# A change to a kernel

A Trainium2 kernel in Tile for eight cores. Each change is traced through the code before it is run; then its result is given, and at the end why.

## The inputs

From the reference program:

~~~python
kernel_name = 'mk_adj_resnorm_d1_adj_r2_f5d0a5'
_drawn_inputs = setup_float32
def setup_float32(seed: int=0):
    np.random.seed(seed)
    _w = jnp.asarray
    def _rec_inputs():
        import jax
        import jax.numpy as jnp
        _gk = jax.random.key(0)
        x = 7.22e-05 + 1 * jax.random.normal(jax.random.fold_in(_gk, 1), (8, 2048, 128), jnp.float32)
        _a = jax.random.bernoulli(jax.random.fold_in(_gk, 2), 0.00195312, (2048, 2048))
        _a = jnp.logical_or(_a, jnp.swapaxes(_a, -1, -2))
        _a = jnp.logical_or(_a, jnp.eye(2048, dtype=bool))
        _af = _a.astype(jnp.float32)
        _af = _af * jax.random.uniform(jax.random.fold_in(_gk, 3), (2048, 2048), jnp.float32, 0.05, 0.119748)
        adj = _af
        return (x, adj)
    x, adj = _rec_inputs()
    def _L0_gnn_setup():
        import jax, jax.numpy as jnp
        import numpy as np
        B, N, F_IN, F_OUT = (8, 2048, 128, 128)
        key = jax.random.key(0)
        k1, k2, k3 = jax.random.split(key, 3)
        H = jax.random.normal(k1, (B, N, F_IN), dtype=jnp.float32)
        W = jax.random.normal(k2, (F_IN, F_OUT), dtype=jnp.float32) * (1.0 / np.sqrt(F_IN))
        A = jax.random.normal(k3, (N, N), dtype=jnp.float32) * (1.414 * np.sqrt(2.0 / (N + N)))
        return {'H': H, 'W': W, 'A': A}
    _L0_gnn_all = _L0_gnn_setup()
    _L0_gnn_in = {k: v for k, v in _L0_gnn_all.items() if k in ('W',)}
    del _L0_gnn_all
    return {'x': x, 'adj': adj, 'L0_gnn_W': _L0_gnn_in['W']}
def setup_float32(seed=0):
    import zlib
    import numpy as np
    out = dict(_drawn_inputs(seed))
    spreads = {}
    factors = {}
    for name, (base, spread) in spreads.items():
        noise = np.random.default_rng([zlib.crc32(name.encode()), seed]).standard_normal(out[name].shape)
        drawn = base * np.exp(spread * noise) if base else spread * noise
        out[name] = jnp.asarray(drawn.astype(out[name].dtype))
    for name, factor in factors.items():
        out[name] = (out[name] * factor).astype(out[name].dtype)
    return out
def setup_inputs():
    return {k: jnp.asarray(v).astype(jnp.bfloat16) for k, v in setup_float32(0).items()}
~~~

## The kernel

This version passes the check below.

~~~python
from concourse import bass, mybir
from concourse.libnrt import (
    CoreAddress,
    get_dma_mask_from_physical,
    logical_to_physical_core_id,
)
from concourse.masks import make_identity
BF = mybir.dt.bfloat16
F32 = mybir.dt.float32
ACT = mybir.ActivationFunctionType
ALU = mybir.AluOpType
AX = mybir.AxisListType
ET = mybir.EngineType
P, K, NB, B, F, J = 128, 16, 256, 8, 128, 2
EPS = 1e-5
FMAX = 3.4028234663852886e38
PARTS = [[(0, 4)], [(4, 8)], [(8, 12), (12, 16)]]
KP = [(c[0][0], c[-1][1]) for c in PARTS]
LAST = len(PARTS) - 1
ON_ACT = [[0, 1], [4, 7], [8, 9, 12, 13]]
def input_shard_spec():
    return {}
def kernel(tc, ins, outs):
    nc = tc.nc
    x, adj, w = ins["x"], ins["adj"], ins["L0_gnn_W"]
    out = outs[0]
    groups = [list(range(8))]
    sync_dep = mybir.DependencyInfo(mybir.DependencyClass.Sync, mybir.DependencyReason.DATA)
    nosync_dep = mybir.DependencyInfo(mybir.DependencyClass.NoSync, mybir.DependencyReason.DATA)
    with (
        tc.sbuf_pool(name="sb", bufs=1) as sb,
        tc.sbuf_pool(name="wk", bufs=3) as wk,
        tc.psum_pool(name="pz", bufs=1) as pz,
        tc.psum_pool(name="po", bufs=4) as po,
    ):
        dall = [sb.tile([P, 8, k1 - k0], F32, name=f"dall{i}") for i, (k0, k1) in enumerate(KP)]
        cuts = [[(1, 8)]] * (B - 1) + [[(1, 4), (4, 8)]]
        recv = [[sb.tile([P, r1 - r0, J * F], BF, name=f"recv{b}_{r0}") for r0, r1 in cuts[b]] for b in range(B)]
        with (
            tc.collective(
                replica_groups=groups,
                shared_outs=[d[:] for d in dall] + [r[:] for rr in recv for r in rr],
                sems=len(KP) + 1 + B,
            ) as cc,
            tc.manual_schedule(engines={ET.PE, ET.SP, ET.DVE, ET.Activation, ET.Pool}),
        ):
            osem = cc.sems[len(KP) :]
            ones = sb.tile([P, NB], BF, name="ones")
            nc.vector.memset(ones[:], 1.0)
            pid = {eng: eng.partition_id() for eng in (nc.vector, nc.scalar, nc.gpsimd)}
            nc.scalar.preload_act_table(ACT.Sqrt)
            def mrows(i):
                return slice(KP[i][0] * P, KP[i][1] * P)
            arow = [[sb.tile([P, (k1 - k0) * P], BF, name=f"arow{i}{j}") for j in range(J)] for i, (k0, k1) in enumerate(KP)]
            acol = [[sb.tile([P, k1 - k0, NB], BF, name=f"acol{k0}") for k0, k1 in ch] for ch in PARTS]
            def load_rows(i, n0, js=range(J)):
                for j in js:
                    nc.sync.dma_start(out=arow[i][j][:], in_=adj[n0 + j * P : n0 + j * P + P, mrows(i)])
            def load_cols(i, n0):
                kb, ke = KP[i]
                cols = adj[mrows(i), n0 : n0 + NB].rearrange("(j p e) n -> j p e n", p=P, e=J)
                for j in range((ke - kb) // J):
                    t = acol[i][j // 2]
                    yield nc.sync.dma_start(out=t[:, j % 2 * J : j % 2 * J + J], in_=cols[j])
            xall = [sb.tile([P, K * F], BF, name=f"x{b}") for b in range(B)]
            xt = [[xall[b][:, kb * F : ke * F].rearrange("p (k f) -> p k f", f=F) for b in range(B)] for kb, ke in KP]
            def load_x(i, b):
                kb, ke = KP[i]
                return nc.sync.dma_start(
                    out=xall[b][:, kb * F : ke * F].rearrange("p (j c) -> p j c", c=J * F),
                    in_=x[b, mrows(i), :].rearrange("(j p e) f -> p j (e f)", p=P, e=J),
                )
            wt = sb.tile([P, F], BF, name="wt")
            behind0, behind1, behind2 = [], [], []
            for arm in tc.SwitchCoreId([ET.SP], n=512):
                n0 = (arm.logical % 8) * NB
                load_rows(0, n0)
                list(load_cols(0, n0))
                load_rows(1, n0)
                list(load_cols(1, n0))
                load_rows(2, n0, [0])
                load_x(0, 0)
            behind0.append(load_x(0, 1))
            for arm in tc.SwitchCoreId([ET.SP], n=512):
                n0 = (arm.logical % 8) * NB
                c2 = load_cols(2, n0)
                load_rows(2, n0, [1])
                load_x(0, 2)
                next(c2)
                next(c2)
                load_x(0, 3)
                behind1.append(load_x(0, 4))
                load_x(0, 5)
                next(c2)
                load_x(0, 6)
                list(c2)
            for b in range(5):
                load_x(1, b)
            nc.sync.dma_start(out=wt[:], in_=w[:, :])
            behind2.append(load_x(2, 0))
            for b in range(1, 4):
                load_x(2, b)
            load_x(2, 4)
            load_x(1, 5)
            load_x(1, 6)
            for i, b in [(2, 5), (0, 7), (1, 7), (2, 6)]:
                load_x(i, b)
            behind_stats = {(1, 1): []}
            for arm in tc.SwitchCoreId([ET.SP], n=512):
                ld = load_x(2, 7)
                if arm.logical % 8:
                    behind_stats[1, 1].append(ld)
            ident = sb.tile([P, P], BF, name="ident")
            make_identity(nc, ident[:])
            pick = sb.tile([P, J, K], F32, name="pick")
            nc.gpsimd.memset(pick[:], 0.0)
            for arm in tc.SwitchCoreId([ET.Pool], n=512):
                for e in range(J):
                    k = arm.logical % 8 * J + e
                    nc.gpsimd.memset(pick[:, e, k : k + 1], 1.0)
            def warm(n):
                t = po.tile([P, 512], F32, name="warm", tag="o")
                for _ in range(n):
                    nc.tensor.matmul(
                        t[:, 0:NB], lhsT=ones[:, 0:P], rhs=ones[:], start=True, stop=True, skip_group_check=True
                    )
            zz = [pz.tile([P, 2, NB], F32, name=f"zz{i}") for i in range(4)]
            S, G = [None] * K, [None] * K
            dpart = [sb.tile([P, k1 - k0], F32, name=f"dpart{i}") for i, (k0, k1) in enumerate(KP)]
            def transposes(i):
                kb, ke = KP[i]
                tp = [po.tile([P, 4, NB], BF, name=f"tp{k0}", tag="o") for k0, _ in PARTS[i]]
                yield tp
                for j in range(J):
                    for t, (k0, k1) in zip(tp, PARTS[i]):
                        for k in range(k0, k1):
                            nc.tensor.transpose(
                                t[:, k - k0, j * P : (j + 1) * P],
                                arow[i][j][:, (k - k % 2 - kb) * P + k % 2 : (k - k % 2 - kb + 2) * P : 2],
                                ident[:],
                            )
                    yield
            def add_half(t, c, raw, a):
                return nc.vector.tensor_tensor(
                    out=raw[:, a : a + 2], in0=t[:, a : a + 2], in1=c[:, a : a + 2], op=ALU.add
                )
            def relu_sums(i, k0, k1, raw):
                first = last = head = None
                for k in range(k0, k1):
                    S[k] = stile[k // 4][:, k % 4]
                    acc = dpart[i][:, k - KP[i][0] : k - KP[i][0] + 1]
                    if k in ON_ACT[i]:
                        head = nc.scalar.activation(out=S[k], in_=raw[:, k % 4], func=ACT.Relu, accum_out=acc)
                    else:
                        last = nc.vector.tensor_scalar(
                            out=S[k], in0=raw[:, k % 4], scalar1=0.0, scalar2=None, op0=ALU.max, op1=ALU.add,
                            accum_out=acc,
                        )
                        first = first or last
                return first, head
            stile = [sb.tile([P, 4, NB], BF, name=f"S{g}") for g in range(K // 4)]
            def new_raw():
                return wk.tile([P, 4, NB], BF, name="raw")
            def exchange(i):
                inc = cc.remote_dma_broadcast_einops(
                    dall[i][:], dpart[i][:], remote_sem=cc.sems[i], repeat="R p f -> S p R f"
                )
                cc.wait_inc(cc.sems[i], inc, acquire=[dall[i][:]])
            dg_all = sb.tile([P, K], F32, name="dg_all")
            dgs = [dg_all[:, kb:ke] for kb, ke in KP]
            drs = [sb.tile([P, ke - kb], F32, name=f"dr{i}") for i, (kb, ke) in enumerate(KP)]
            dn = sb.tile([P, J], F32, name="dn")
            dds = [sb.tile([P, ke - kb], F32, name=f"dd{i}") for i, (kb, ke) in enumerate(KP)]
            def scale_sum(i):
                nc.vector.tensor_reduce(
                    out=dgs[i], in_=dall[i][:].rearrange("p r k -> p k r"), axis=AX.X, op=ALU.add
                )
            def scale_root(i):
                dg = dgs[i]
                nc.vector.scalar_tensor_tensor(
                    out=dg, in0=dg, scalar=0.0, in1=dg, op0=ALU.is_le, op1=ALU.add
                )
                nc.scalar.sqrt(drs[i][:], dg)
            def scale_head(i):
                nc.vector.reciprocal(dds[i][:], drs[i][:])
            def scale_tail(i, ks):
                last = None
                for k in ks:
                    G[k] = sb.tile([P, NB], BF, name=f"G{k}")
                    dd = dds[i][:, k - KP[i][0] : k - KP[i][0] + 1]
                    if k in (7, 15):
                        nc.gpsimd.tensor_scalar(out=G[k][:], in0=S[k], scalar1=dd, scalar2=None, op0=ALU.mult)
                    elif k in (2, 5, 10, 13):
                        nc.scalar.activation(out=G[k][:], in_=S[k], func=ACT.Copy, scale=dd)
                    else:
                        last = nc.vector.tensor_scalar(out=G[k][:], in0=S[k], scalar1=dd, scalar2=None, op0=ALU.mult)
                return last
            def gemm(i, b, ks=None):
                kb, ke = KP[i]
                z = zz[b % 4][:, b // 4]
                for k in ks or range(kb, ke):
                    nc.tensor.matmul(
                        z, lhsT=xt[i][b][:, k - kb], rhs=G[k][:], start=k == 0 and b < 4, stop=False,
                        skip_group_check=True,
                    )
            def half_gemm(e, k0, k1):
                for i, (kb, ke) in enumerate(KP):
                    for k in range(max(k0, kb), min(k1, ke)):
                        nc.tensor.matmul(
                            zl[e], lhsT=xt[i][B - 1][:, k - kb], rhs=G[k][:, e::2], start=False, stop=False,
                            skip_group_check=True,
                        )
            if True:
                warm(10)
                t0 = transposes(0)
                tp0 = next(t0)
                list(t0)
                warm(6)
                raw = new_raw()
                add_half(tp0[0], acol[0][0], raw, 0)
                add_half(tp0[0], acol[0][0], raw, 2)
                _, gate = relu_sums(0, 0, 1, raw)
                relu_sums(0, 1, 4, raw)
                for ld in behind0:
                    tc.add_manual_dep(ld.ins, gate.ins.name, sync_dep, reason="loads behind the exchange")
                exchange(0)
                t1 = transposes(1)
                tp1 = next(t1)
                list(t1)
                raw = new_raw()
                add_half(tp1[0], acol[1][0], raw, 0)
                scale_sum(0)
                scale_root(0)
                add_half(tp1[0], acol[1][0], raw, 2)
                scale_head(0)
                gate = scale_tail(0, range(4))
                relu_sums(1, 4, 8, raw)
                for ld in behind1:
                    tc.add_manual_dep(ld.ins, gate.ins.name, sync_dep, reason="loads behind the exchange")
                exchange(1)
                warm(5)
                t2 = transposes(2)
                tp2 = next(t2)
                next(t2)
                warm(3)
                for b in range(3):
                    gemm(0, b)
                list(t2)
                gemm(0, 3)
                for b in range(4, B - 1):
                    gemm(0, b)
                raws = [new_raw() for _ in tp2]
                add_half(tp2[0], acol[2][0], raws[0], 0)
                scale_sum(1)
                add_half(tp2[0], acol[2][0], raws[0], 2)
                relu_sums(2, 8, 9, raws[0])
                scale_root(1)
                relu_sums(2, 9, 12, raws[0])
                scale_head(1)
                scale_tail(1, (4, 5, 7, 6))
                add_half(tp2[1], acol[2][1], raws[1], 0)
                gate = add_half(tp2[1], acol[2][1], raws[1], 2)
                relu_sums(2, 12, 16, raws[1])
                for ld in behind2:
                    tc.add_manual_dep(ld.ins, gate.ins.name, sync_dep, reason="loads behind the exchange")
                exchange(2)
                for b in range(3):
                    gemm(1, b)
                scale_sum(2)
                scale_root(2)
                gemm(1, 3)
                gemm(1, 4, range(4, 6))
                gemm(1, 4, range(6, 8))
                zl = [None, zz[3][:, 1, 0:P]]
                scale_head(2)
                scale_tail(2, range(8, 11))
                junk = sb.tile([P, J, K], F32, name="junk")
                for e in range(J):
                    nc.vector.scalar_tensor_tensor(
                        out=junk[:, e], in0=dg_all[:], scalar=1.0, in1=pick[:, e], op0=ALU.mult, op1=ALU.mult,
                        accum_out=dn[:, e : e + 1],
                    )
                scale_tail(2, range(11, 15))
                dns = sb.tile([P, J], F32, name="dns")
                nc.scalar.sqrt(dns[:], dn[:])
                scale_tail(2, range(15, 16))
                epsd = sb.tile([P, J], F32, name="epsd")
                xs = [sb.tile([P, J * F], BF, name=f"xs{b}") for b in range(B)]
                def own_x(eng, b, e):
                    return xall[b][:, bass.ds(pid[eng] * (J * F) + e * F, F)]
                def neg_own(eng, b):
                    for e in range(J):
                        eng.tensor_scalar(
                            out=xs[b][:, e * F : (e + 1) * F], in0=own_x(eng, b, e), scalar1=dns[:, e : e + 1],
                            scalar2=-1.0, op0=ALU.mult, op1=ALU.mult,
                        )
                neg_own(nc.vector, 0)
                nc.vector.tensor_scalar(out=epsd[:], in0=dn[:], scalar1=EPS, scalar2=None, op0=ALU.mult)
                neg_own(nc.vector, 1)
                for b in (2, 3):
                    neg_own(nc.gpsimd, b)
                ndns = sb.tile([P, J], F32, name="ndns")
                nc.vector.tensor_scalar(out=ndns[:], in0=dns[:], scalar1=-1.0, scalar2=None, op0=ALU.mult)
                def neg_own_on_act(b, es):
                    for e in es:
                        nc.scalar.activation(
                            out=xs[b][:, e * F : (e + 1) * F], in_=own_x(nc.scalar, b, e), func=ACT.Copy,
                            scale=ndns[:, e : e + 1],
                        )
            def ship(done):
                for arm in tc.SwitchCoreId([ET.Pool, ET.SP], n=512):
                    base = arm.logical - arm.logical % 8
                    rank = arm.logical % 8
                    phys0 = logical_to_physical_core_id(base, arm.node_id_4)
                    me = arm.pa.phys % 128
                    mask = get_dma_mask_from_physical(me, phys0)
                    dsts = [out[b].rearrange("(r q e) o -> q r (e o)", r=8, e=J) for b in range(B)]
                    own = [rows[0].ob[:] for rows in done[:-1]] + [oblast[:]]
                    def finish_own(b):
                        done[b][0].normalise_on_pool()
                        if rank == 0:
                            nc.sync.dma_start(out=dsts[b][:, 0], in_=own[b])
                    finish_own(0)
                    for b, rows in enumerate(done):
                        if rank == 0 and b + 1 < B:
                            finish_own(b + 1)
                        elif rank and b:
                            finish_own(b)
                        if len(rows) == 1:
                            parts = [(rows[0].ob[:], slice(0, J * F))]
                        else:
                            parts = [(r.ob, slice(e * F, (e + 1) * F)) for e, r in enumerate(rows)]
                        for h, (r0, r1) in enumerate(cuts[b]):
                            sem = osem[b + h]
                            if r0 <= rank < r1:
                                for o_ap, r_sl in parts:
                                    cc.remote_dma(
                                        recv[b][h][:, rank - r0, r_sl], o_ap, remote_sem=sem,
                                        pid=CoreAddress.from_physical(phys0).pnc, routing_id=arm.pa.rid,
                                        dma_engine_mask=mask,
                                    )
                            if rank == 0:
                                count = 0
                                for r_ in range(r0, r1):
                                    src = logical_to_physical_core_id(base + r_, arm.node_id_4)
                                    count += len(parts) * bin(get_dma_mask_from_physical(src, me)).count("1")
                                cc.wait_inc(sem, count, acquire=[recv[b][h][:]])
                                nc.sync.dma_start(out=dsts[b][:, r0:r1], in_=recv[b][h][:])
            oblast = sb.tile([P, J * F], BF, name="oblast")
            class Rows:
                def __init__(self, b, z, es):
                    self.b, self.es, self.ne = b, es, len(es)
                    self.y = wk.tile([P, NB], BF, name="y")[:, 0 : P * self.ne]
                    nc.scalar.mul(self.y, z, -1.0)
                def scores(self):
                    b, es, ne = self.b, self.es, self.ne
                    o = po.tile([P, 4, F], F32, name="o", tag="o")
                    for i in range(ne):
                        nc.tensor.matmul(
                            o[:, i], lhsT=self.y[:, i::ne], rhs=wt[:], start=True, stop=True, skip_group_check=True
                        )
                    self.u = sb.tile([P, ne, F], F32, name=f"u{b}_{es[0]}")
                    nc.vector.scalar_tensor_tensor(
                        out=self.u[:, 0:ne], in0=o[:, 0:ne], scalar=0.0,
                        in1=xs[b][:, es[0] * F : (es[-1] + 1) * F].rearrange("p (e f) -> p e f", f=F),
                        op0=ALU.max, op1=ALU.subtract,
                    )
                def stats(self):
                    self.st = [wk.tile([P, 6], F32, name=f"st{i}") for i in range(self.ne)]
                    for i in range(self.ne):
                        gate = nc.vector.bn_stats(out=self.st[i][:], in_=self.u[:, i])
                        for ld in behind_stats.get((self.b, i), []):
                            tc.add_manual_dep(ld.ins, gate.ins.name, sync_dep, reason="loads behind the sends")
                def aggregate(self):
                    self.mv = wk.tile([P, J, 2], F32, name="mv")
                    for i in range(self.ne):
                        nc.vector.bn_aggr(out=self.mv[:, i], in_=self.st[i][:])
                    if self.ne == J:
                        self.nm = sb.tile([P, J], F32, name=f"nm{self.b}")
                        nc.vector.tensor_scalar(
                            out=self.nm[:], in0=self.mv[:, :, 0], scalar1=-1.0, scalar2=None, op0=ALU.mult
                        )
                def roots(self):
                    self.sd = wk.tile([P, J], F32, name="sd")
                    for i, e in enumerate(self.es):
                        nc.scalar.activation(
                            out=self.sd[:, i : i + 1], in_=self.mv[:, i, 1:2], func=ACT.Sqrt, bias=epsd[:, e : e + 1]
                        )
                def reciprocals(self):
                    self.rs = sb.tile([P, J], F32, name=f"rs{self.b}_{self.es[0]}")
                    self.done = nc.vector.reciprocal(self.rs[:, 0 : self.ne], self.sd[:, 0 : self.ne])
                def normalise(self):
                    ne, u, mv, rs = self.ne, self.u, self.mv, self.rs
                    if ne == J:
                        ob = self.ob = sb.tile([P, J * F], BF, name=f"ob{self.b}")
                    else:
                        ob = self.ob = oblast[:, self.es[0] * F : (self.es[0] + 1) * F]
                    self.on_pool = [] if ne == 1 else [0, 1] if self.b < 5 else [1]
                    if 0 not in self.on_pool:
                        self.done = nc.vector.tensor_scalar(
                            out=ob[:, 0:F], in0=u[:, 0], scalar1=mv[:, 0, 0:1], scalar2=rs[:, 0:1],
                            op0=ALU.subtract, op1=ALU.mult,
                        )
                def normalise_on_pool(self):
                    for e in self.on_pool:
                        nc.gpsimd.tensor_scalar(
                            out=self.ob[:, e * F : (e + 1) * F], in0=self.u[:, e], scalar1=self.nm[:, e : e + 1],
                            scalar2=self.rs[:, e : e + 1], op0=ALU.add, op1=ALU.mult,
                        )
            done_rows = [[] for _ in range(B)]
            def step(prev, b, z, es):
                cur = Rows(b, z, es)
                done_rows[b].append(cur)
                if b in (2, 3, 4):
                    neg_own_on_act(b + 2, [0])
                if prev:
                    prev.roots()
                if b in (2, 3, 4):
                    neg_own_on_act(b + 2, [1])
                elif b == 5:
                    neg_own_on_act(b + 2, [0, 1])
                cur.scores()
                if prev:
                    prev.reciprocals()
                if b == 1:
                    prev.normalise()
                cur.stats()
                if b > 1:
                    prev.normalise()
                cur.aggregate()
                return cur
            kb, ke = KP[LAST]
            prev = None
            def add_own(b):
                for e in range(J):
                    nc.tensor.matmul(
                        zz[b % 4][:, b // 4, e::2], lhsT=xs[b][:, e * F : (e + 1) * F], rhs=ident[:],
                        start=False, stop=e == J - 1, skip_group_check=True,
                    )
            def rows_of(b, prev):
                return step(prev, b, zz[b % 4][:, b // 4], [0, 1])
            for b in range(B - 1):
                if b >= 5:
                    gemm(1, b)
                order = [8, 9, 10, 11, 13, 15, 12, 14] if b == 0 else list(range(kb, ke))
                first = {5: 2, 6: 1}.get(b, 5)
                gemm(LAST, b, order[:first])
                if b:
                    prev = rows_of(b - 1, prev)
                gemm(LAST, b, order[first:])
                add_own(b)
            b = B - 1
            def half_own(e, start, stop):
                nc.tensor.matmul(
                    zl[e], lhsT=xs[b][:, e * F : (e + 1) * F], rhs=ident[:], start=start, stop=stop,
                    skip_group_check=True,
                )
            zl[0] = po.tile([P, 512], F32, name="zl0", tag="o")[:, 0:P]
            half_own(0, True, False)
            half_gemm(0, 0, 10)
            r5, r6 = prev, Rows(b - 1, zz[(b - 1) % 4][:, (b - 1) // 4], [0, 1])
            r5.roots()
            r5.reciprocals()
            r6.scores()
            r5.normalise()
            r6.stats()
            r6.aggregate()
            half_gemm(0, 10, K)
            half_gemm(1, 0, 12)
            first = Rows(b, zl[0], [0])
            r6.roots()
            first.scores()
            half_gemm(1, 12, K)
            half_own(1, False, True)
            last = Rows(b, zl[1], [1])
            r6.reciprocals()
            first.stats()
            r6.normalise()
            first.aggregate()
            last.scores()
            first.roots()
            last.stats()
            first.reciprocals()
            last.aggregate()
            first.normalise()
            last.roots()
            last.reciprocals()
            last.normalise()
            done_rows[b - 1].append(r6)
            done_rows[b] += [first, last]
            ship(done_rows)
~~~

## The check

Each version is built for the chip and then run in the instruction-level simulator with its race detector on. The run must end, and the outputs must be finite and agree with the reference within bounds. A version can fail by a data race, a semaphore race, a deadlock, NaN or inf, wrong values, a read of memory that it has not written, or a refusal by the build. The simulator fills memory that was never written with NaN and refuses most reads of bytes that still belong to an earlier tile. Tile gives a tile its slot at its first write; tiles of one tag take their slots in the order in which the code first writes them, while other ready work may be reordered; a deadlock over slots is found when the kernel is built.

## Change 1, to the kernel above

~~~diff
--- before.py
+++ after.py
@@ -56,12 +56,13 @@
             def load_rows(i, n0, js=range(J)):
                 for j in js:
                     nc.sync.dma_start(out=arow[i][j][:], in_=adj[n0 + j * P : n0 + j * P + P, mrows(i)])
-            def load_cols(i, n0):
+            def load_cols(i, n0, js=None):
                 kb, ke = KP[i]
                 cols = adj[mrows(i), n0 : n0 + NB].rearrange("(j p e) n -> j p e n", p=P, e=J)
-                for j in range((ke - kb) // J):
+                for j in js or range((ke - kb) // J):
                     t = acol[i][j // 2]
-                    yield nc.sync.dma_start(out=t[:, j % 2 * J : j % 2 * J + J], in_=cols[j])
+                    queue = nc.scalar if i < 2 and j else nc.sync
+                    yield queue.dma_start(out=t[:, j % 2 * J : j % 2 * J + J], in_=cols[j])
             xall = [sb.tile([P, K * F], BF, name=f"x{b}") for b in range(B)]
             xt = [[xall[b][:, kb * F : ke * F].rearrange("p (k f) -> p k f", f=F) for b in range(B)] for kb, ke in KP]
             def load_x(i, b):
@@ -71,15 +72,17 @@
                     in_=x[b, mrows(i), :].rearrange("(j p e) f -> p j (e f)", p=P, e=J),
                 )
             wt = sb.tile([P, F], BF, name="wt")
-            behind0, behind1, behind2 = [], [], []
-            for arm in tc.SwitchCoreId([ET.SP], n=512):
+            behind0, behind1, behind2, behind_rows0 = [], [], [], []
+            for arm in tc.SwitchCoreId([ET.SP, ET.Activation], n=512):
                 n0 = (arm.logical % 8) * NB
                 load_rows(0, n0)
                 list(load_cols(0, n0))
                 load_rows(1, n0)
-                list(load_cols(1, n0))
+                list(load_cols(1, n0, [0]))
                 load_rows(2, n0, [0])
                 load_x(0, 0)
+            for arm in tc.SwitchCoreId([ET.Activation], n=512):
+                behind_rows0 += load_cols(1, (arm.logical % 8) * NB, [1])
             behind0.append(load_x(0, 1))
             for arm in tc.SwitchCoreId([ET.SP], n=512):
                 n0 = (arm.logical % 8) * NB
@@ -134,12 +137,12 @@
                 for j in range(J):
                     for t, (k0, k1) in zip(tp, PARTS[i]):
                         for k in range(k0, k1):
-                            nc.tensor.transpose(
+                            tr = nc.tensor.transpose(
                                 t[:, k - k0, j * P : (j + 1) * P],
                                 arow[i][j][:, (k - k % 2 - kb) * P + k % 2 : (k - k % 2 - kb + 2) * P : 2],
                                 ident[:],
                             )
-                    yield
+                    yield tr
             def add_half(t, c, raw, a):
                 return nc.vector.tensor_tensor(
                     out=raw[:, a : a + 2], in0=t[:, a : a + 2], in1=c[:, a : a + 2], op=ALU.add
@@ -214,6 +217,9 @@
                 warm(10)
                 t0 = transposes(0)
                 tp0 = next(t0)
+                gate = next(t0)
+                for ld in behind_rows0:
+                    tc.add_manual_dep(ld.ins, gate.ins.name, sync_dep, reason="loads in the order of their use")
                 list(t0)
                 warm(6)
                 raw = new_raw()
~~~

### Trace

1. The hunks in order.
 - `load_cols` gains `js` and a queue choice. It touches the `acol` tiles, and DMAs are now also issued by the Scalar queue.
 - The lists gain `behind_rows0`. The first switch now covers SP and Activation, and group 1's column load is cut to `[0]`.
 - A new Activation-only switch issues group 1's `j=1` and collects the handles.
 - `transposes` yields its last transpose, `tr`, after each `j`.
 - The main sequence takes a second `next(t0)` as `gate` and adds sync dependencies from the collected loads to it.

2. `for j in js or range((ke - kb) // J)`: are all column pieces still written once?
 - Group 0: `js=None`, (4-0)//2 = 2, so j = 0, 1. Both go to `acol[0][0]`, at slots 0:2 and 2:4.
 - Group 1: `[0]` writes `acol[1][0][:, 0:2]` in the first switch. `[1]` writes `[:, 2:4]` in the new one. Both lists are non-empty and therefore truthy.
 - Group 2: `js=None`, (16-8)//2 = 4, so j = 0..3. j = 0, 1 go to `acol[2][0]`, and j = 2, 3 to `acol[2][1]`.
 The source is `cols[j]`, indexed by the same j. Every slot has one writer, and coverage equals the earlier version's.

3. Queues: `queue = nc.scalar if i < 2 and j else nc.sync`. Group 0 j=0 is SP and j=1 is Scalar. Group 1 j=0 is SP and j=1 is Scalar. Group 2 is SP throughout because `i < 2` is false.
 Does any switch issue on an engine it does not name? The first switch names SP and Activation and uses both. The new one names Activation and issues only `[1]`, a Scalar DMA. The later SP switch calls `load_cols(2, n0)`, which is SP only. The engine sets match.
 Legality: the load is bf16 to bf16, with no cast or accumulate. The Trainium skill's DMA page says plain DMAs may be issued from SP or ACT as HWDGE, so the Scalar queue is legal. The destination has 128 partitions in dim 0, so partition addressing is unchanged.

4. Is the generator consumed inside the arm? `behind_rows0 += load_cols(1, (arm.logical % 8) * NB, [1])` extends the list by iterating the generator at once. The DMA is therefore traced in the arm, and its handle is appended per arm.
 For rank 0 n0 is 0, for rank 3 it is 768, and for rank 7 it is 1792. The column slice ends at 2048 at most, which is within `adj`. Nothing is left unissued.

5. The readers. `add_half(tp0[0], acol[0][0], raw, 0)` reads slots 0:2, from SP's DMA. `add_half(tp0[0], acol[0][0], raw, 2)` reads slots 2:4, now from the Scalar DMA. Group 1 is the same with `acol[1][0]`.
 The two queues are not ordered with one another, and the DMA page says only a full completion count proves landing. What orders DVE after the Scalar DMA? The accesses are through tiles with Tile's dependency records, so the read after write receives a wait on that DMA's own completion. `tc.manual_schedule` fixes engine order and the code shows no hand-written wait for the old SP loads either, so data waits come from the tracked tiles. The halves are disjoint, so no write-write order is needed between the queues. No unordered access appears.

6. Does `tr` exist, and is the gate the intended instruction? `tp0 = next(t0)` returns the tile list. `gate = next(t0)` runs j=0: four transposes, k = 0..3, from `arow[0][0]`, and yields the k=3 one. `list(t0)` runs j=1 and ends.
 For group 2, `next(t2)` twice and then `list(t2)` give the same sequence as before. For group 1, `list(t1)` merely discards handles. `gate` is rebound later by `_, gate = relu_sums(0, 0, 1, raw)`, after the new loop has used it. The PE instruction order is unchanged, as are the `tp0` slot and the banks. `gate.ins.name` assumes the transpose returns a handle as the Vector builders do; the printed lines do not show that return value.

7. Deadlock question: the Scalar DMA of group 1 j=1 is early in ACT's order and now waits for a PE instruction. Does that PE instruction need anything ACT does later?
 ACT order: `preload_act_table`, the group 0 j=1 DMA (no wait), the group 1 j=1 DMA (waits for gate), then relu k=0 and the rest.
 PE order up to the gate: `warm(10)` needs `ones` (DVE memset). Transposes k=0..3 need `ident` and `arow[0][0]`. `ident` comes from `make_identity(nc, ident[:])`, whose body is not printed; it stands just ahead of Pool lines. `arow[0][0]` is SP's first load.
 PSUM tag "o" has four slots. The `warm` tile takes one and `tp0` another, so neither waits for a release. None of these depends on an ACT instruction behind the DMA, barring the unseen body of `make_identity`.

8. Do SP's own gates close a ring through ACT? `behind0` holds `load_x(0, 1)`, which waits for the ACT relu of k=0. That relu waits for ACT to pass the gated DMA and for DVE's `add_half`, which needs `acol[0][0]` (j=0 from SP, j=1 from ACT, both issued earlier) and the j=1 transposes (`arow[0][1]`, SP's second load).
 Everything required precedes `load_x(0, 1)` on SP. The SP loads ahead of it (`load_rows(1)`, column half 0, `load_rows(2, n0, [0])`, `load_x(0, 0)`) have no gate.
 Group 1's second `add_half` on DVE waits for the gated DMA, which waits for PE's j=0. It comes after group 0's adds and relu sums in DVE order. `exchange(1)` comes later still. The wait graph is a line.

9. Had the gated DMA been inside the joint SP and Activation switch, SP might have been held with it as a unit. It is in an Activation-only switch, after the joint one, so only ACT waits. The joint arms contain no waits on later work. Could SP's `load_x(0, 1)` be held by the ACT-only switch? Not as part of that block, since it is on another engine, not named there; it waits through the relu of k=0, as in step 8.

10. Is a dependency from an instruction inside an arm to a later-traced gate expressible? `behind_stats[1, 1].append(ld)` has exactly that form: an SP load in an arm, tied later to a `bn_stats` by `add_manual_dep`. The direction of the arguments is also that of `behind0`, whose stated reason is loads behind the exchange. The new case differs in the engine and in that every arm contributes a load, so all arms have the same DMA count and the same wait.

11. Semaphores: the DMA page warns that two DMAs in flight sharing a semaphore can satisfy a wait early. Tile allots the DMA completion semaphores; no printed line assigns one here. If one were shared between an SP DMA and the gated Scalar DMA, the required order would follow the schedule order, and step 8 leaves no reverse path to make a ring. `cc.sems` counts and the receive counts in `ship` are untouched. How the builder divides lanes over two issuing engines in arms is not shown.

12. ACT state across the new branches: `pid` for `nc.scalar` is taken before the switches and used in `own_x` afterwards. Pool has the same shape, with its switch for `pick` between `partition_id()` and `neg_own(nc.gpsimd, ...)`. The ACT functions are unchanged, and the activation page says a load is placed before every activation needing one. Space does not grow, as there are no new tiles.

13. Weighing. No access is left without a writer, no slice is lost or written twice, and no wait ring is found. The riskiest new access is DVE's read of `acol[1][0][:, 2:4]`, filled by the gated Scalar DMA. The tracked tile dependency orders it, and `gate = next(t0)` sits ahead of every PE instruction that needs ACT. The remaining risk is the builder's handling of gated DMAs in Activation arms. The forecast is a pass.

Verdict before the run: it passes the check (chance of passing: 85 in 100).

### Result

The version passed the check.

## Why change 1 passed

A near version deadlocked:

~~~text
concourse.bass_interp.DeadlockException: Deadlock detected!
Core 0, ins I-151, BassTileSwitchBlock from kernel.py::76 deadlocked waiting for instruction I-11990, InstMatmult from kernel.py::138 to complete in instruction I-151
Core 0, ins I-5272, InstDMACopy from kernel.py::70 deadlocked waiting for instruction I-12005, InstActivation from kernel.py::154 to complete in instruction I-5272
Core 0, ins I-5272, InstDMACopy from kernel.py::70 deadlocked waiting for instruction I-151, BassTileSwitchBlock from kernel.py::76 to start in instruction I-5272
[cut]
~~~

From that version to this one:

~~~diff
--- before.py
+++ after.py
@@ -57,8 +57,8 @@
                 for j in js:
                     nc.sync.dma_start(out=arow[i][j][:], in_=adj[n0 + j * P : n0 + j * P + P, mrows(i)])
-            def load_cols(i, n0):
+            def load_cols(i, n0, js=None):
                 kb, ke = KP[i]
                 cols = adj[mrows(i), n0 : n0 + NB].rearrange("(j p e) n -> j p e n", p=P, e=J)
-                for j in range((ke - kb) // J):
+                for j in js or range((ke - kb) // J):
                     t = acol[i][j // 2]
                     queue = nc.scalar if i < 2 and j else nc.sync
@@ -79,7 +79,9 @@
                 list(load_cols(0, n0))
                 load_rows(1, n0)
-                behind_rows0.append(list(load_cols(1, n0))[1])
+                list(load_cols(1, n0, [0]))
                 load_rows(2, n0, [0])
                 load_x(0, 0)
+            for arm in tc.SwitchCoreId([ET.Activation], n=512):
+                behind_rows0 += load_cols(1, (arm.logical % 8) * NB, [1])
             behind0.append(load_x(0, 1))
             for arm in tc.SwitchCoreId([ET.SP], n=512):
~~~

The riskiest point is where the gated load `load_cols(1, ..., [1])` is issued. It waits, through `tc.add_manual_dep(ld.ins, gate.ins.name, sync_dep, ...)`, for the last j=0 transpose, k=3, of group 0. That transpose reads `arow[0][0]`, which `load_rows(0, n0)` fills.

In the near version the gated load stood in the same SP and Activation switch as `load_rows(0, n0)`: `behind_rows0.append(list(load_cols(1, n0))[1])`. Its message says that I-151, a `BassTileSwitchBlock`, waits for I-11990, an `InstMatmult`, to complete, likely the gate transpose. So a dependency of one instruction in an arm held the whole block before it started. The transpose in turn needed rows loaded inside that block. This closing leg is likely, as the printed message is cut before it. I-5272, likely `load_x(0, 1)`, waits for I-151 to start and so hangs behind it.

The rule that a switch block waits as a unit comes from the message. Here `for arm in tc.SwitchCoreId([ET.Activation], n=512):` holds only the gated load, and the joint switch keeps `[0]`. The held block therefore contains nothing that the gate transpose needs, and the `js` parameter lets j=0 and j=1 be issued separately.

On a chip. No chip run of this version is shown, and a pass in the simulator leaves that open.

The trace in hindsight. The forecast was right. Step 9 decided it: it saw that in a joint switch SP "might have been held with it as a unit", which the near version's message confirms. It did not carry this on to `arow[0][0]`, the load inside the block that closes the ring; steps 7 and 8 supply that for the passing version.

Step 8 overstates one input: it says the relu of k=0 waits for `add_half`, "which needs `acol[0][0]` (j=0 from SP, j=1 from ACT". That relu reads `raw[:, 0]`, written by the call with a=0, which reads `c[:, 0:2]`: j=0 only. The conclusion stands.

The pass settles, for the simulator, the doubts in steps 6, 7 and 11: the transpose's returned handle, the unseen `make_identity` body, and the allotment of DMA semaphores.

To carry over. When a load inside a `SwitchCoreId` arm is given a dependency on a later instruction, check every other instruction in that switch block on every engine it names: the block waits as a unit, so none of them may feed the instruction waited for.
